# A change to a kernel

A Trainium2 kernel in Tile for eight cores. Each change is traced through the code before it is run; then its result is given, and at the end why.

## The reference

~~~python
import numpy as np
import jax
import jax.numpy as jnp
def _softmax(x, axis=-1):
    return jax.nn.softmax(x, axis=axis)
def _gelu(x):
    return jax.nn.gelu(x, approximate=True)
def _silu(x):
    return jax.nn.silu(x)
def _sigmoid(x):
    return jax.nn.sigmoid(x)
def _layernorm(x, axis=-1, eps=1e-05):
    m = jnp.mean(x, axis=axis, keepdims=True)
    v = jnp.var(x, axis=axis, keepdims=True)
    return (x - m) / jnp.sqrt(v + eps)
def _scatter_add(tgt, idx, src, axis=0):
    return tgt.at[idx].add(src)
def _segment_sum(src, seg, n):
    return jax.ops.segment_sum(src, seg, n)
kernel_name = 'mk_prb_d1_jaxref_r8_b68d18'
def setup_float32(seed: int=0):
    np.random.seed(seed)
    _w = jnp.asarray
    def _L0_attn_setup():
        import jax, jax.numpy as jnp
        import numpy as np
        INV_SQRT_M = 1.0 / np.sqrt(256.0).astype(np.float32)
        def _kernel_features(x, random_matrix):
            x_proj = jnp.einsum('bhsd,dm->bhsm', x, random_matrix)
            return (jax.nn.elu(x_proj) + 1.0) * INV_SQRT_M
        key = jax.random.key(0)
        ks = jax.random.split(key, 7)
        B, S, D, H, M = (4, 512, 128, 16, 32)
        hd = D // H
        std = 1.0 / np.sqrt(D)
        return {'x': jax.random.normal(ks[0], (B, S, D), jnp.float32), 'Wq': jax.random.normal(ks[1], (D, D), jnp.float32) * std, 'bq': jnp.zeros((D,), jnp.float32), 'Wk': jax.random.normal(ks[2], (D, D), jnp.float32) * std, 'bk': jnp.zeros((D,), jnp.float32), 'Wv': jax.random.normal(ks[3], (D, D), jnp.float32) * std, 'bv': jnp.zeros((D,), jnp.float32), 'Wo': jax.random.normal(ks[4], (D, D), jnp.float32) * std, 'bo': jnp.zeros((D,), jnp.float32), 'random_matrix': jax.random.normal(ks[5], (hd, M), jnp.float32)}
    _L0_attn_in = _L0_attn_setup()
    def _L0_ffn_setup():
        import jax, jax.numpy as jnp
        import numpy as np
        D = 128
        H = 512
        O = 128
        E = 8
        K = 2
        key = jax.random.key(0)
        ks = jax.random.split(key, 8)
        B, S = (2, 256)
        x = jax.random.normal(ks[0], (B, S, D), dtype=jnp.float32)
        s = 0.02
        Wr = jax.random.normal(ks[1], (D, E), dtype=jnp.float32) * s
        br = jnp.zeros((E,), dtype=jnp.float32)
        W1 = jax.random.normal(ks[2], (E, D, H), dtype=jnp.float32) * s
        b1 = jnp.zeros((E, H), dtype=jnp.float32)
        W2 = jax.random.normal(ks[3], (E, H, O), dtype=jnp.float32) * s
        b2 = jnp.zeros((E, O), dtype=jnp.float32)
        return {'x': x, 'Wr': Wr, 'br': br, 'W1': W1, 'b1': b1, 'W2': W2, 'b2': b2}
    _L0_ffn_in = _L0_ffn_setup()
    _d = {'L0_attn_x': _L0_attn_in['x'], 'L0_attn_Wq': _L0_attn_in['Wq'], 'L0_attn_bq': _L0_attn_in['bq'], 'L0_attn_Wk': _L0_attn_in['Wk'], 'L0_attn_bk': _L0_attn_in['bk'], 'L0_attn_Wv': _L0_attn_in['Wv'], 'L0_attn_bv': _L0_attn_in['bv'], 'L0_attn_Wo': _L0_attn_in['Wo'], 'L0_attn_bo': _L0_attn_in['bo'], 'L0_attn_random_matrix': _L0_attn_in['random_matrix'], 'L0_ffn_Wr': _L0_ffn_in['Wr'], 'L0_ffn_br': _L0_ffn_in['br'], 'L0_ffn_W1': _L0_ffn_in['W1'], 'L0_ffn_b1': _L0_ffn_in['b1'], 'L0_ffn_W2': _L0_ffn_in['W2'], 'L0_ffn_b2': _L0_ffn_in['b2']}
    _x0 = _d['L0_attn_x']
    _d['L0_attn_x'] = jax.random.normal(jax.random.fold_in(jax.random.key(0), 1), (16, 256, 128), dtype=_x0.dtype)
    del _x0
    return _d
def reference_float32(L0_attn_x, L0_attn_Wq, L0_attn_bq, L0_attn_Wk, L0_attn_bk, L0_attn_Wv, L0_attn_bv, L0_attn_Wo, L0_attn_bo, L0_attn_random_matrix, L0_ffn_Wr, L0_ffn_br, L0_ffn_W1, L0_ffn_b1, L0_ffn_W2, L0_ffn_b2):
    def _L0_attn_ref(x, Wq, bq, Wk, bk, Wv, bv, Wo, bo, random_matrix):
        import jax, jax.numpy as jnp
        import numpy as np
        INV_SQRT_M = 1.0 / np.sqrt(256.0).astype(np.float32)
        def _kernel_features(x, random_matrix):
            x_proj = jnp.einsum('bhsd,dm->bhsm', x, random_matrix)
            return (jax.nn.elu(x_proj) + 1.0) * INV_SQRT_M
        B, S, D = x.shape
        hd, M = random_matrix.shape
        H = D // hd
        q = (x @ Wq + bq).reshape(B, S, H, hd).transpose(0, 2, 1, 3)
        k = (x @ Wk + bk).reshape(B, S, H, hd).transpose(0, 2, 1, 3)
        v = (x @ Wv + bv).reshape(B, S, H, hd).transpose(0, 2, 1, 3)
        q_prime = _kernel_features(q, random_matrix)
        k_prime = _kernel_features(k, random_matrix)
        kv = jnp.einsum('bhsm,bhsd->bhmd', k_prime, v)
        k_sum = k_prime.sum(axis=2)
        out = jnp.einsum('bhsm,bhmd->bhsd', q_prime, kv)
        normalizer = jnp.einsum('bhsm,bhm->bhs', q_prime, k_sum)[..., None]
        normalizer = jnp.maximum(normalizer, 1e-06)
        out = out / normalizer
        out = out.transpose(0, 2, 1, 3).reshape(B, S, D)
        return out @ Wo + bo
    def _L0_ffn_ref(x, Wr, br, W1, b1, W2, b2):
        import jax, jax.numpy as jnp
        import numpy as np
        D = 128
        H = 512
        O = 128
        E = 8
        K = 2
        B, S, _ = x.shape
        T = B * S
        xf = x.reshape(T, D)
        logits = xf @ Wr + br
        topk_logits, topk_idx = jax.lax.top_k(logits, K)
        gates = jax.nn.softmax(topk_logits, axis=1)
        dense_gates = jnp.zeros((T, E), dtype=logits.dtype).at[jnp.arange(T)[:, None], topk_idx].set(gates)
        h = jax.nn.relu(jnp.einsum('td,edh->teh', xf, W1) + b1)
        y = jnp.einsum('teh,eho->teo', h, W2) + b2
        out = jnp.einsum('te,teo->to', dense_gates, y)
        return out.reshape(B, S, O)
    x = L0_attn_x
    xn = _layernorm(x, axis=-1)
    x = x + _L0_attn_ref(xn, L0_attn_Wq, L0_attn_bq, L0_attn_Wk, L0_attn_bk, L0_attn_Wv, L0_attn_bv, L0_attn_Wo, L0_attn_bo, L0_attn_random_matrix) + _L0_ffn_ref(xn, L0_ffn_Wr, L0_ffn_br, L0_ffn_W1, L0_ffn_b1, L0_ffn_W2, L0_ffn_b2)
    return x
_drawn_inputs = setup_float32
def setup_float32(seed=0):
    import zlib
    import numpy as np
    out = dict(_drawn_inputs(seed))
    spreads = {'L0_attn_bq': (0.0, 2.0),
     'L0_attn_bk': (0.0, 2.0),
     'L0_attn_bv': (0.0, 0.1),
     'L0_attn_bo': (0.0, 0.1),
     'L0_ffn_br': (0.0, 0.1),
     'L0_ffn_b1': (0.0, 0.382),
     'L0_ffn_b2': (0.0, 0.1)}
    factors = {'L0_attn_Wq': 3.366}
    for name, (base, spread) in spreads.items():
        noise = np.random.default_rng([zlib.crc32(name.encode()), seed]).standard_normal(out[name].shape)
        drawn = base * np.exp(spread * noise) if base else spread * noise
        out[name] = jnp.asarray(drawn.astype(out[name].dtype))
    for name, factor in factors.items():
        out[name] = (out[name] * factor).astype(out[name].dtype)
    return out
def setup_inputs():
    return {k: jnp.asarray(v).astype(jnp.bfloat16) for k, v in setup_float32(0).items()}
def reference(**inputs):
    out = reference_float32(**{k: v.astype(jnp.float32) for k, v in inputs.items()})
    return jax.tree.map(lambda v: v.astype(jnp.bfloat16), out)
~~~

## The kernel

This version passes the check below.

~~~python
import concourse.bass as bass
import concourse.tile as tile
from concourse import mybir
from concourse.libnrt import (
    PhysicalAddress,
    get_dma_mask_from_physical,
    logical_to_physical_core_id,
)
from concourse.kernels.custom_comms.operand import DstId, remote_transfer
ACT = mybir.ActivationFunctionType
OP = mybir.AluOpType
BF = mybir.dt.bfloat16
F32 = mybir.dt.float32
U16 = mybir.dt.uint16
ENG = mybir.EngineType
POOL = ENG.Pool
E = 8
ORDER = (
    "xn1.D tv.P lg0.P tq.P wf0.A ra0a.D warm.1 T1.P wt1.A ra0b.D dd0.A xT1.D k01.P wv.A ra0c.D k00.P "
    "rb0.D lg1.P ek01.A k10.P k11.P v.P ra1a.D ek00.A dg01.G gt0.P ra1b.D dg00.G sub1.D dd1.A gtc0.A "
    "dg03.G ra1c.D vx.A rb1.D warm.2 xg001.P dg02.G fm1.P xg001c.A sub3.G sk01.D warm.1 gt1.P wf1.A "
    "xg023.P gtc1.D u010.P sk00.D xg023c.A u011.P sub2.G q00.P r010.D r011.A q01.P u031.P sub4.D "
    "eq00.A u030.P sub5.G r031.D u020.P r030.A d010.P sq00.D d011.P eq01.A u021.P sub0.G d031.P "
    "r020.D r021.A u150.P d030.P sq01.D ek11.A d020.P d021.P ek10.A u000.P sk11.D u001.P r000.A "
    "kv0.P u151.P sk10.D sub7.G q11.P r001.A d000.P kvm0.D eq11.A kv1.P gx045.D d001.P nu0.P sub6.G "
    "kvm1.D u050.P sq11.D u071.P r050.A u051.P nc0.D u040.P r051.A gx13.G d050.P u041.P r040.A "
    "gx12.D u060.P r071.D gx14.G u131.P r041.A d040.P r150.D r131.A u130.P gx101.G u140.P r130.A "
    "u141.P r151.D aT0.P u070.P r140.A r141.D d071.P gx167.G ac0.A u120.P u101.P r070.D r120.A "
    "u110.P u121.P r101.D r110.A d041.P u061.P r121.A r060.D u100.P u161.P r100.A u171.P r061.D "
    "u170.P r161.A u160.P r171.D d060.P r160.A d061.P r170.D d051.P d070.P u111.P f0.D q10.P r111.A "
    "ao0.P d131.P eq10.A g0.D d151.P d171.P d111.P sq10.D d120.P d140.P d160.P nu1.P d101.P nc1.D "
    "d110.P d141.P d161.P d150.P d100.P aT1.P d170.P ac1.A d130.P d121.P ao1.P f1.D"
).split()
G_HALVES = {0, 1}
G_LOADS = ("W67", "G0b", "V45", "G1a", "G1b", "V67", "WO")
def input_shard_spec():
    return {"L0_attn_x": (("core_a", "core_b", "hbm"), None, None)}
def kernel(tc, ins, outs):
    nc = tc.nc
    x = ins["L0_attn_x"]
    out = outs[0]
    W1, W2 = ins["L0_ffn_W1"], ins["L0_ffn_W2"]
    b1, b2 = ins["L0_ffn_b1"], ins["L0_ffn_b2"]
    with (
        tc.sbuf_pool(name="const", bufs=1) as cp,
        tc.sbuf_pool(name="work", bufs=1) as wp,
        tc.sbuf_pool(name="hbuf", bufs=44) as hp,
        tc.psum_pool(name="bank", bufs=7) as pb,
        tc.psum_pool(name="acc", bufs=1) as pa,
        tc.manual_schedule(engines={ENG.PE, ENG.Activation, ENG.DVE, ENG.Pool, ENG.SP}),
    ):
        def bank():
            return pb.tile([128, 512], F32, name="bank")
        def ctile(name, shape, dt=BF):
            return cp.tile(shape, dt, name=name)
        x_sb = ctile("x_sb", [128, 2, 2, 128])
        wq, wk = ctile("wq", [128, 128]), ctile("wk", [128, 128])
        rrep = ctile("rrep", [128, 32])
        wrv, wrv2 = ctile("wrv", [128, 136]), ctile("wrv2", [128, 136])
        w1, w1b = ctile("w1", [128, E, 512]), ctile("w1b", [128, E, 512])
        w2 = ctile("w2", [128, E, 4, 128])
        wo, b2x = ctile("wo", [128, 128]), ctile("b2x", [128, 128])
        zero = ctile("zero", [128, 512])
        wt = [ctile(f"wt{n}", [128, 128]) for n in range(2)]
        gext = ctile("gext", [128, 4, 128])
        xn = ctile("xn", [128, 4, 128])
        vext = ctile("vext", [128, 4, 16, 9])
        every = [ctile(f"every{n}", [128, 8, w]) for n, w in enumerate((256, 256))]
        xT, gT, aT = ctile("xT", [128, 512]), ctile("gT", [128, 512]), ctile("aT", [128, 512])
        nc.vector.memset(zero[:], 0.0)
        nc.vector.memset(b2x[:], 0.0)
        nc.vector.memset(gext[:], 0.0)
        nc.vector.memset(gext[:, :, 8:9], 1.0)
        nc.vector.memset(xn[:, :, 127:128], 1.0)
        nc.vector.memset(vext[:, :, :, 8:9], 1.0)
        def load_w1(e0, n):
            es = slice(e0, e0 + n)
            nc.sync.dma_start(out=w1[0:127, es, :], in_=W1[es, 0:127, :].rearrange("e d h -> d e h"))
            nc.sync.dma_start(out=w1b[:, es, :], in_=W1[es, 127, :].partition_broadcast(128))
        def load_w2(e0, n):
            es = slice(e0, e0 + n)
            nc.sync.dma_start(out=w2[:, es], in_=W2[es].rearrange("e (p c) o -> p e c o", c=4))
        xv = x.rearrange("b (p i) d -> p b i d", i=2)
        nc.sync.dma_start(out=x_sb[:, 0], in_=xv[:, 0])
        nc.sync.dma_start(out=rrep[:], in_=ins["L0_attn_random_matrix"][:, :].partition_broadcast(16))
        nc.sync.dma_start(out=x_sb[:, 1], in_=xv[:, 1])
        nc.scalar.preload_act_table_set("natural_log_exp_and_others")
        nc.sync.dma_start(out=wk[:], in_=ins["L0_attn_Wk"][:, :])
        nc.sync.dma_start(out=wrv[:, 0:8], in_=ins["L0_ffn_Wr"][:, :])
        nc.sync.dma_start(out=wrv2[127:128, 0:8], in_=ins["L0_ffn_br"][None, :])
        nc.sync.dma_start(out=wq[:], in_=ins["L0_attn_Wq"][:, :])
        nc.sync.dma_start(out=wrv2[127:128, 8:136], in_=ins["L0_attn_bv"][None, :])
        load_w1(0, 1)
        load_w1(1, 1)
        load_w1(2, 2)
        load_w1(4, 2)
        load_w2(0, 2)
        load_w2(2, 2)
        ident = ctile("ident", [128, 128])
        nc.gpsimd.memset(ident[:], 1.0)
        nc.gpsimd.affine_select(out=ident[:], in_=ident[:], compare_op=OP.is_equal, fill=0.0, base=0, pattern=[[-1, 128]], channel_multiplier=1)
        nc.gpsimd.dma_start(out=wt[0][:, 127:128], in_=ins["L0_attn_bk"].rearrange("(p o) -> p o", o=1))
        nc.gpsimd.dma_start(out=wt[1][:, 127:128], in_=ins["L0_attn_bq"].rearrange("(p o) -> p o", o=1))
        smat = ctile("smat", [128, 128])
        nc.gpsimd.affine_select(out=smat[:], in_=ident[:], compare_op=OP.is_ge, fill=-1.0, base=126, pattern=[[0, 128]], channel_multiplier=-1)
        nc.gpsimd.dma_start(out=wrv[:, 8:136], in_=ins["L0_attn_Wv"][:, :])
        e127, epst, neg1 = ctile("e127", [128, 1], F32), ctile("epst", [128, 1], F32), ctile("neg1", [128, 1], F32)
        nc.gpsimd.memset(epst[:], 1e-5)
        nc.gpsimd.tensor_copy(e127[:], ident[:, 127:128])
        nc.gpsimd.memset(neg1[:], -1.0)
        bd = ctile("bd", [128, 16, 32])
        nc.gpsimd.affine_select(out=bd[:], in_=rrep[:].unsqueeze(1).broadcast_to([128, 16, 32]), compare_op=OP.is_ge, fill=0.0, base=0, pattern=[[-8, 16], [0, 32]], channel_multiplier=1)
        nc.gpsimd.affine_select(out=bd[:], in_=bd[:], compare_op=OP.is_ge, fill=0.0, base=7, pattern=[[8, 16], [0, 32]], channel_multiplier=-1)
        nc.gpsimd.dma_start(out=w1[127:128, :, :], in_=b1[:, :][None])
        iota8 = ctile("iota8", [128, 8], U16)
        nc.gpsimd.iota(iota8[:], pattern=[[1, 8]], base=0, channel_multiplier=0, allow_small_or_imprecise_dtypes=True)
        hm4 = ctile("hm4", [128, 4])
        nc.gpsimd.memset(hm4[:], 1.0)
        nc.gpsimd.affine_select(out=hm4[:], in_=hm4[:], compare_op=OP.is_ge, fill=0.0, base=0, pattern=[[-32, 4]], channel_multiplier=1)
        nc.gpsimd.affine_select(out=hm4[:], in_=hm4[:], compare_op=OP.is_ge, fill=0.0, base=31, pattern=[[32, 4]], channel_multiplier=-1)
        acc0 = pa.tile([128, 512], F32, name="acc")
        def warm(n):
            for _ in range(n):
                nc.tensor.matmul(acc0[:], lhsT=zero[:, 0:128], rhs=zero[:], start=True, stop=True)
        warm(7)
        xf = x_sb[:].rearrange("p b i d -> p (b i) d")
        st, mv, rs = ctile("st", [128, 4, 6], F32), ctile("mv", [128, 4, 2], F32), ctile("rs", [128, 4], F32)
        def sums(b):
            for t in (2 * b, 2 * b + 1):
                nc.vector.bn_stats(out=st[:, t, :], in_=xf[:, t, :])
        def stats(b):
            for t in (2 * b, 2 * b + 1):
                nc.vector.bn_aggr(out=mv[:, t, :], in_=st[:, t, :])
        def rstd(b):
            sl = slice(2 * b, 2 * b + 2)
            nc.scalar.activation(rs[:, sl], mv[:, sl, 1], ACT.Ln, bias=epst[:])
            nc.scalar.activation(rs[:, sl], rs[:, sl], ACT.Exp, scale=-0.5)
        def normalize(b):
            for t in (2 * b, 2 * b + 1):
                nc.vector.tensor_scalar(out=xn[:, t, 0:127], in0=xf[:, t, 0:127], scalar1=mv[:, t, 0:1], scalar2=rs[:, t : t + 1], op0=OP.subtract, op1=OP.mult)
        def transpose_x(pt, b):
            ptb = pt[:].bitcast(BF)
            for i in range(2):
                t = 2 * b + i
                nc.tensor.transpose(out=ptb[:, i * 128 : i * 128 + 128], in_=xn[:, t, :], identity=ident[:])
        def copy_xT(pt, b, act=False):
            (nc.scalar.copy if act else nc.vector.tensor_copy)(xT[:, b * 256 : b * 256 + 256], pt[:].bitcast(BF)[:, 0:256])
        def xs(t):
            return xT[:, t * 128 : t * 128 + 128]
        mx, mi = ctile("mx", [128, 4, 8], F32), ctile("mi", [128, 4, 8], U16)
        dd, dp = ctile("dd", [128, 4], F32), ctile("dp", [128, 4], F32)
        gm = ctile("gm", [128, 4, 2, 8], F32)
        kp, qp = ctile("kp", [128, 4, 512]), ctile("qp", [128, 2, 4, 256])
        wfold = [ctile(f"wf{n}", [128, 512]) for n in range(2)]
        G = ctile("G", [128, 2, E, 256])
        gdram = [nc.dram_tensor(f"gdram{b}", [8, 256], BF) for b in range(2)]
        xg = ctile("xg", [128, 2, E, 256])
        diag = ctile("diag", [128, 2, 2, E, 128])
        w1v = w1[:].rearrange("p e (h c) -> p e h c", c=4)
        vf = vext[:].rearrange("p t h d -> p t (h d)")
        kvm = ctile("kvm", [128, 2, 4, 4, 9])
        ans = [ctile(f"an{b}", [128, 2, 16, 8]) for b in range(2)]
        nm = [ctile(f"nm{b}", [128, 2, 16], F32) for b in range(2)]
        ob = [ctile(f"ob{b}", [128, 256]) for b in range(2)]
        ob0p = ctile("ob0p", [128, 256], F32)
        outv = out.rearrange("(r b) (p i) d -> b p r (i d)", b=2, i=2)
        P, H, accs = {}, {}, {0: acc0}
        DECOUPLE = True
        done = set()
        late = {n[1:3] for n in ORDER if n[0] == "m" and n[1].isdigit()}
        downs = [n for n in ORDER if n[0] == "d" and n[1] in "01" and n.endswith(".P")]
        if not DECOUPLE:
            downs += [n for n in ORDER if n == "ao0.P"]
        downs += [n for n in ORDER if n == "ao1.P"]
        downs.sort(key=ORDER.index)
        half = {n: 1 if n.startswith(("d1", "ao1")) else 0 for n in downs}
        firsts = {b: next(n for n in downs if half[n] == b) for b in range(2)}
        lasts = {b: [n for n in downs if half[n] == b][-1] for b in range(2)}
        def t_fm(n):
            P[f"fm{n}"] = p = bank()
            nc.tensor.matmul(p[:], lhsT=wt[n][:], rhs=bd[:].rearrange("p h m -> p (h m)"), start=True, stop=True)
        def t_wf(n):
            nc.scalar.activation(wfold[n][:], P[f"fm{n}"][:], ACT.Identity, bias=e127[:])
        def t_T1():
            P["T1"] = p = bank()
            transpose_x(p, 1)
        def t_xT1(act):
            copy_xT(P["T1"], 1, act)
        def t_tq():
            P["tq"] = p = bank()
            nc.tensor.matmul(p[:, 0:128], lhsT=wq[:], rhs=smat[:], start=True, stop=True)
        def t_wt1():
            nc.scalar.copy(wt[1][:, 0:127], P["tq"][:, 0:127])
        def t_tv():
            P["tv"] = p = bank()
            nc.tensor.matmul(p[:, 0:128], lhsT=smat[:], rhs=wrv[:, 8:136], start=True, stop=True)
        def t_wv(act):
            (nc.scalar.copy if act else nc.vector.tensor_copy)(wrv2[0:127, 8:136], P["tv"][0:127, 0:128])
        def t_lg(b):
            P[f"lg{b}"] = p = bank()
            for i in range(2):
                nc.tensor.matmul(p[:, i * 8 : i * 8 + 8], lhsT=xs(2 * b + i), rhs=wrv2[:, 0:8], start=True, stop=True)
        def t_ra(b, part):
            p = P[f"lg{b}"]
            sl = slice(2 * b, 2 * b + 2)
            if part == "a":
                for i in range(2):
                    nc.vector.max(out=mx[:, 2 * b + i, :], in_=p[:, i * 8 : i * 8 + 8])
                nc.vector.tensor_sub(dd[:, sl], mx[:, sl, 1], mx[:, sl, 0])
                return
            if part == "c":
                nc.vector.tensor_tensor(out=gm[:, sl], in0=iota8[:].unsqueeze(1).unsqueeze(1).broadcast_to([128, 2, 2, 8]), in1=mi[:, sl, 0:2].unsqueeze(3).broadcast_to([128, 2, 2, 8]), op=OP.is_equal)
                return
            for i in range(2):
                nc.vector.max_index(out=mi[:, 2 * b + i, :], in_max=mx[:, 2 * b + i, :], in_values=p[:, i * 8 : i * 8 + 8])
        def t_dd(b):
            sl = slice(2 * b, 2 * b + 2)
            nc.scalar.activation(dd[:, sl], dd[:, sl], ACT.Exp)
        def t_rb(b):
            sl = slice(2 * b, 2 * b + 2)
            nc.vector.tensor_scalar(out=dp[:, sl], in0=dd[:, sl], scalar1=1.0, scalar2=None, op0=OP.add)
            nc.vector.tensor_tensor(out=gm[:, sl, 1, :], in0=gm[:, sl, 1, :], in1=dd[:, sl].unsqueeze(2).broadcast_to([128, 2, 8]), op=OP.mult)
            nc.vector.reciprocal(dp[:, sl], dp[:, sl])
            nc.vector.tensor_add(gm[:, sl, 0, :], gm[:, sl, 0, :], gm[:, sl, 1, :])
            nc.vector.tensor_tensor(out=gext[:, sl, 0:8], in0=gm[:, sl, 0, :], in1=dp[:, sl].unsqueeze(2).broadcast_to([128, 2, 8]), op=OP.mult)
        def t_k(b, h):
            P[f"k{b}{h}"] = p = bank()
            nc.tensor.matmul(p[:], lhsT=xs(2 * b + h), rhs=wfold[0][:], start=True, stop=True)
        def t_q(b, h):
            P[f"q{b}{h}"] = p = bank()
            for j in range(2):
                g = 2 * h + j
                nc.tensor.matmul(p[:, j * 256 : j * 256 + 256], lhsT=wfold[1][:, g * 128 : g * 128 + 128], rhs=xT[:, b * 256 : b * 256 + 256], start=True, stop=True)
        def t_e(n):
            H["e" + n] = e = hp.tile([128, 512], BF, name="e")
            nc.scalar.activation(e[:], P[n][:], ACT.Exp, bias=neg1[:])
        def t_y(n):
            H["y" + n] = y = hp.tile([128, 512], BF, name="y")
            nc.scalar.activation(y[:], P[n][:], ACT.Relu, bias=neg1[:])
        def t_s(n, eng):
            b, h = int(n[1]), int(n[2])
            dst = kp[:, 2 * b + h, :] if n[0] == "k" else qp[:, b, 2 * h : 2 * h + 2, :].rearrange("p g t -> p (g t)")
            if "y" + n in H:
                eng.scalar_tensor_tensor(out=dst, in0=H["e" + n][:], scalar=1.0, in1=H["y" + n][:], op0=OP.min, op1=OP.add)
            else:
                eng.scalar_tensor_tensor(out=dst, in0=H["e" + n][:], scalar=1.0, in1=P[n][:], op0=OP.min, op1=OP.max)
        def t_v():
            P["v"] = p = bank()
            for t in range(4):
                nc.tensor.matmul(p[:, t * 128 : t * 128 + 128], lhsT=xs(t), rhs=wrv2[:, 8:136], start=True, stop=True)
        def t_vx():
            nc.scalar.copy(vext[:, :, :, 0:8], P["v"][:].rearrange("p (t h d) -> p t h d", t=4, d=8))
        def t_sub(e, eng):
            eng.tensor_sub(w1[0:127, e, :], w1[0:127, e, :], w1b[0:127, e, :])
        def t_dg(b, e):
            nc.gpsimd.affine_select(
                out=diag[:, b, :, e, :],
                in_=gext[:, 2 * b : 2 * b + 2, e : e + 1].broadcast_to([128, 2, 128]),
                compare_op=OP.is_equal, fill=0.0, base=0, pattern=[[0, 2], [-1, 128]], channel_multiplier=1,
            )
        def t_xg(n):
            b = int(n[2])
            P[n] = p = bank()
            for j, e in enumerate(map(int, n[3:])):
                for i in range(2):
                    o = j * 256 + i * 128
                    nc.tensor.matmul(p[:, o : o + 128], lhsT=xn[:, 2 * b + i, :], rhs=diag[:, b, i, e, :], start=True, stop=True)
        def t_xgc(n, act):
            b, e0, k = int(n[2]), int(n[3]), len(n) - 3
            src = P[n][:, 0 : k * 256].rearrange("p (e t) -> p e t", t=256)
            (nc.scalar.copy if act else nc.vector.tensor_copy)(xg[:, b, e0 : e0 + k, :], src)
        def t_gx(n, eng):
            b, e0, k = int(n[2]), int(n[3]), len(n) - 3
            eng.tensor_tensor(
                out=xg[:, b, e0 : e0 + k, :],
                in0=G[:, b, e0 : e0 + k, :],
                in1=xT[:, b * 256 : b * 256 + 256].unsqueeze(1).broadcast_to([128, k, 256]),
                op=OP.mult,
            )
        gated = {(int(n[2]), int(e)) for n in ORDER if n[:2] in ("gx", "xg") for e in n.split(".")[0].rstrip("c")[3:]}
        def t_u(b, e, h):
            P[f"u{b}{e}{h}"] = p = bank()
            src = xg[:, b, e, :] if (b, e) in gated else xT[:, b * 256 : b * 256 + 256]
            for j in range(2):
                nc.tensor.matmul(p[:, j * 256 : j * 256 + 256], lhsT=w1v[:, e, :, 2 * h + j], rhs=src, start=True, stop=True)
        def t_r(b, e, h, act):
            H[f"h{b}{e}{h}"] = r = hp.tile([128, 2, 256], BF, name="h")
            p = P[f"u{b}{e}{h}"][:].rearrange("p (c t) -> p c t", c=2)
            if act:
                nc.scalar.activation(r[:], p, ACT.Relu)
            elif (b, e) in gated or f"{b}{e}" in late:
                nc.vector.tensor_scalar(out=r[:], in0=p, scalar1=0.0, scalar2=None, op0=OP.max)
            else:
                nc.vector.scalar_tensor_tensor(out=r[:], in0=p, scalar=0.0, in1=G[:, b, e, :].unsqueeze(1).broadcast_to([128, 2, 256]), op0=OP.max, op1=OP.mult)
        def t_m(b, e, h, eng):
            r = H[f"h{b}{e}{h}"]
            eng.tensor_tensor(out=r[:], in0=r[:], in1=G[:, b, e, :].unsqueeze(1).broadcast_to([128, 2, 256]), op=OP.mult)
        def acc_mm(task, b, i, k, n, lhsT, rhs):
            nc.tensor.matmul(
                accs[b][:, i * 128 : i * 128 + 128], lhsT=lhsT, rhs=rhs,
                start=(task == firsts[b] and i == 0 and k == 0),
                stop=(task == lasts[b] and i == 1 and k == n - 1),
            )
        def t_d(task, b, e, h):
            if task == firsts[1]:
                accs[1] = pa.tile([128, 512], F32, name="acc")
            r = H[f"h{b}{e}{h}"]
            for i in range(2):
                for c in range(2):
                    acc_mm(task, b, i, c, 2, r[:, c, i * 128 : i * 128 + 128], w2[:, e, 2 * h + c, :])
        def t_gt(b):
            P[f"gt{b}"] = p = bank()
            for i in range(2):
                nc.tensor.transpose(out=p[:].bitcast(BF)[:, i * 128 : i * 128 + 128], in_=gext[:, 2 * b + i, :], identity=ident[:])
        def t_gtc(b, act):
            cols = slice(b * 256, b * 256 + 256)
            (nc.scalar.copy if act else nc.vector.tensor_copy)(gT[:, cols], P[f"gt{b}"][:].bitcast(BF)[:, 0:256])
            done.add(b)
            if not done >= G_HALVES:
                return
            for k in sorted(G_HALVES):
                nc.sync.dma_start(out=gdram[k][:, :], in_=gT[0:8, k * 256 : k * 256 + 256])
            for n in G_LOADS:
                if n[0] == "G":
                    k, e0 = int(n[1]), 4 * (n[2] == "b")
                    nc.sync.dma_start(out=G[:, k, e0 : e0 + 4], in_=gdram[k][e0 : e0 + 4, :].partition_broadcast(128))
                elif n == "W67":
                    load_w1(6, 2)
                elif n[0] == "V":
                    load_w2(int(n[1]), 2)
                else:
                    nc.sync.dma_start(out=wo[:], in_=ins["L0_attn_Wo"][:, :])
                    nc.sync.dma_start(out=b2x[0:8, :], in_=b2[:, :])
                    nc.sync.dma_start(out=b2x[8:9, :], in_=ins["L0_attn_bo"][None, :])
            done.clear()
        def t_kv(b):
            P[f"kv{b}"] = p = bank()
            for g in range(4):
                for i in range(2):
                    t = 2 * b + i
                    nc.tensor.matmul(p[:, g * 36 : g * 36 + 36], lhsT=kp[:, t, g * 128 : g * 128 + 128], rhs=vf[:, t, g * 36 : g * 36 + 36], start=(i == 0), stop=(i == 1))
        def t_kvm(b):
            nc.vector.tensor_tensor(
                out=kvm[:, b],
                in0=P[f"kv{b}"][:, 0:144].rearrange("p (n h d) -> p n h d", n=4, d=9),
                in1=hm4[:].unsqueeze(1).unsqueeze(3).broadcast_to([128, 4, 4, 9]),
                op=OP.mult,
            )
        def t_nu(b):
            P[f"nu{b}"] = p = bank()
            for i in range(2):
                for g in range(4):
                    o = i * 144 + g * 36
                    nc.tensor.matmul(p[:, o : o + 36], lhsT=qp[:, b, g, i * 128 : i * 128 + 128], rhs=kvm[:, b, g].rearrange("p h d -> p (h d)"), start=True, stop=True)
        def t_nc(b):
            pav = P[f"nu{b}"][:, 0:288].rearrange("p (i h d) -> p i h d", i=2, d=9)
            nc.vector.tensor_scalar(out=nm[b][:], in0=pav[:, :, :, 8], scalar1=256e-6, scalar2=None, op0=OP.max)
            nc.vector.reciprocal(nm[b][:], nm[b][:])
            nc.vector.tensor_tensor(out=ans[b][:], in0=pav[:, :, :, 0:8], in1=nm[b][:].unsqueeze(3).broadcast_to([128, 2, 16, 8]), op=OP.mult)
        def t_aT(b):
            P[f"aT{b}"] = p = bank()
            for i in range(2):
                nc.tensor.transpose(out=p[:].bitcast(BF)[:, i * 128 : i * 128 + 128], in_=ans[b][:, i].rearrange("p h d -> p (h d)"), identity=ident[:])
        def t_ac(b):
            nc.scalar.copy(aT[:, b * 256 : b * 256 + 256], P[f"aT{b}"][:].bitcast(BF)[:, 0:256])
        def t_ao(task, b):
            apart = DECOUPLE and b == 0
            if apart:
                P["ao0"] = p = bank()
            for i in range(2):
                sl = slice((2 * b + i) * 128, (2 * b + i) * 128 + 128)
                for k, (l, w) in enumerate(((gT, b2x), (aT, wo))):
                    if apart:
                        nc.tensor.matmul(p[:, i * 128 : i * 128 + 128], lhsT=l[:, sl], rhs=w[:], start=(k == 0), stop=(k == 1))
                    else:
                        acc_mm(task, b, i, k, 2, l[:, sl], w[:])
        def t_f(cc, b):
            xb = x_sb[:, b].rearrange("p i d -> p (i d)")
            if DECOUPLE and b == 0:
                nc.vector.tensor_tensor(out=ob0p[:], in0=accs[0][:, 0:256], in1=xb, op=OP.add)
                return
            nc.vector.tensor_tensor(out=ob[b][:], in0=accs[b][:, 0:256], in1=xb, op=OP.add)
            gather(cc, b)
        def t_g(cc, b):
            nc.vector.tensor_tensor(out=ob[0][:], in0=P["ao0"][:, 0:256], in1=ob0p[:], op=OP.add)
            gather(cc, 0)
        def gather(cc, b):
            near, far = cc.sems[2 * b], cc.sems[2 * b + 1]
            for arm in tc.SwitchCoreId([POOL, ENG.SP], n=256):
                base = arm.logical - arm.logical % 8
                phys = [logical_to_physical_core_id(base + r, arm.node_id_4, trn_type="TRN2") for r in range(8)]
                masks = [get_dma_mask_from_physical(p, phys[0]) for p in phys]
                r = arm.logical % 8
                if r == 0:
                    cc.wait_entry_barrier(synchronizes=[every[b][:]])
                    nc.sync.dma_start(out=outv[b, :, 0, :], in_=ob[b][:])
                    for sem, lo, hi in ((near, 1, 4), (far, 4, 8)):
                        cc.wait_inc(sem, sum(bin(m).count("1") for m in masks[lo:hi]), acquire=[every[b][:, lo:hi, :]])
                        nc.sync.dma_start(out=outv[b, :, lo:hi, :], in_=every[b][:, lo:hi, :])
                else:
                    dst = PhysicalAddress.from_phys(phys[0])
                    cc.remote_dma_fused([
                        remote_transfer(
                            dst_ids=[DstId(rid=dst.rid, pnc=dst.pnc)],
                            dma_engine_mask=masks[r],
                            remote_sem=(near if r < 4 else far).sem,
                            src=ob[b][:],
                            dst=every[b][:, r, :],
                        )
                    ])
        sums(0)
        stats(0)
        rstd(0)
        pt = bank()
        nc.tensor.matmul(pt[:, 0:128], lhsT=wk[:], rhs=smat[:], start=True, stop=True)
        nc.scalar.copy(wt[0][:, 0:127], pt[:, 0:127])
        pr = bank()
        nc.tensor.matmul(pr[:, 0:8], lhsT=smat[:], rhs=wrv[:, 0:8], start=True, stop=True)
        sums(1)
        stats(1)
        rstd(1)
        normalize(0)
        nc.vector.tensor_copy(wrv2[0:127, 0:8], pr[0:127, 0:8])
        px = bank()
        transpose_x(px, 0)
        t_fm(0)
        copy_xT(px, 0)
        def run(cc, task):
            n, eng = task.split(".")
            act = eng == "A"
            if n == "warm":
                warm(int(eng))
            elif n[:2] == "xg":
                t_xgc(n[:-1], act) if n[-1] == "c" else t_xg(n)
            elif n[:2] in ("ra", "rb", "dd", "dg", "gx", "wf", "wt", "wv", "tq", "tv", "gt", "kv", "nu", "nc", "aT", "ac", "ao", "fm", "lg", "T1", "xT", "xn", "vx"):
                if n[:2] == "ra":
                    t_ra(int(n[2]), n[3])
                elif n in ("wv", "xT1"):
                    TASKS[n](act)
                elif n in ("tq", "tv", "wt1", "T1", "vx"):
                    TASKS[n]()
                elif n[:2] == "gx":
                    t_gx(n, nc.gpsimd if eng == "G" else nc.vector)
                elif n[:3] == "gtc":
                    t_gtc(int(n[3]), act)
                elif n[:2] == "xn":
                    normalize(1)
                elif n[:2] == "dg":
                    t_dg(int(n[2]), int(n[3]))
                elif n[:2] == "ao":
                    t_ao(task, int(n[2]))
                elif n[:3] == "kvm":
                    t_kvm(int(n[3]))
                else:
                    TASKS[n[:2]](int(n[2:]))
            elif n[:3] == "sub":
                t_sub(int(n[3]), nc.vector if eng == "D" else nc.gpsimd)
            elif n == "v":
                t_v()
            elif n[0] in "kq":
                TASKS[n[0]](int(n[1]), int(n[2]))
            elif n[0] == "s":
                t_s(n[1:], nc.gpsimd if eng == "G" else nc.vector)
            elif n[0] in "ey":
                TASKS[n[0]](n[1:])
            elif n[0] == "u":
                t_u(int(n[1]), int(n[2]), int(n[3]))
            elif n[0] == "m":
                t_m(int(n[1]), int(n[2]), int(n[3]), nc.gpsimd if eng == "G" else nc.vector)
            elif n[0] == "r":
                t_r(int(n[1]), int(n[2]), int(n[3]), act)
            elif n[0] == "d":
                t_d(task, int(n[1]), int(n[2]), int(n[3]))
            elif n[0] == "f":
                t_f(cc, int(n[1]))
            elif n[0] == "g":
                t_g(cc, 0)
        TASKS = dict(gt=t_gt, tq=t_tq, tv=t_tv, wv=t_wv, wt1=t_wt1, T1=t_T1, xT1=t_xT1, vx=t_vx,
                     rb=t_rb, dd=t_dd, wf=t_wf, kv=t_kv, nu=t_nu, nc=t_nc, aT=t_aT, ac=t_ac, fm=t_fm, lg=t_lg,
                     k=t_k, q=t_q, e=t_e, y=t_y)
        split = next(k for k, n in enumerate(ORDER) if n in downs)
        for n in ORDER[:split]:
            run(None, n)
        with tc.collective(replica_groups=[list(range(8))], shared_outs=[ev[:] for ev in every], sems=4) as cc:
            for n in ORDER[split:]:
                run(cc, n)
~~~

## The check

Each version is built for the chip and then run in the instruction-level simulator with its race detector on. The run must end, and the outputs must be finite and agree with the reference within bounds. A version can fail by a data race, a semaphore race, a deadlock, NaN or inf, wrong values, a read of memory that it has not written, or a refusal by the build. The simulator fills memory that was never written with NaN and refuses most reads of bytes that still belong to an earlier tile. Tile gives a tile its slot at its first write; tiles of one tag take their slots in the order in which the code first writes them, while other ready work may be reordered; a deadlock over slots is found when the kernel is built. The race detector takes semaphore waits and drains, with what follows from them, as order. Queue order serves between TensorE's matmuls and transposes, except in the row-tile case below; on another engine it does not order a compute instruction's write after an earlier compute instruction's read, whatever the distance. It also counts as data races, when nothing orders them, two engines on one PSUM bank and 32-partition quadrant, reads included; two matmuls from different row tiles of one tiling mode into one bank and quadrant; and two Pool instructions in which different Q7 cores both read or both write the same 16 partitions, the cores being counted from each operand's start partition. A wait on an engine's compute instruction covers its earlier compute instructions. Most reads of SBUF or PSUM bytes last written under another tensor's name are refused, padding included.

## Change 1, to the kernel above

~~~diff
--- before.py
+++ after.py
@@ -14,9 +14,10 @@
 U16 = mybir.dt.uint16
 ENG = mybir.EngineType
 POOL = ENG.Pool
+EU = 2.718281828459045
 E = 8
 ORDER = (
-    "xn1.D tv.P lg0.P tq.P wf0.A ra0a.D warm.1 T1.P wt1.A ra0b.D dd0.A xT1.D k01.P wv.A ra0c.D k00.P "
+    "tv.P lg0.P tq.P wf0.A ra0a.D warm.1 T1.P wt1.A ra0b.D dd0.A xT1.D k01.P wv.A ra0c.D k00.P "
     "rb0.D lg1.P ek01.A k10.P k11.P v.P ra1a.D ek00.A dg01.G gt0.P ra1b.D dg00.G sub1.D dd1.A gtc0.A "
     "dg03.G ra1c.D vx.A rb1.D warm.2 xg001.P dg02.G fm1.P xg001c.A sub3.G sk01.D warm.1 gt1.P wf1.A "
     "xg023.P gtc1.D u010.P sk00.D xg023c.A u011.P sub2.G q00.P r010.D r011.A q01.P u031.P sub4.D "
@@ -82,16 +83,16 @@
             nc.sync.dma_start(out=w2[:, es], in_=W2[es].rearrange("e (p c) o -> p e c o", c=4))
         xv = x.rearrange("b (p i) d -> p b i d", i=2)
         nc.sync.dma_start(out=x_sb[:, 0], in_=xv[:, 0])
+        nc.sync.dma_start(out=x_sb[:, 1], in_=xv[:, 1])
         nc.sync.dma_start(out=rrep[:], in_=ins["L0_attn_random_matrix"][:, :].partition_broadcast(16))
-        nc.sync.dma_start(out=x_sb[:, 1], in_=xv[:, 1])
         nc.scalar.preload_act_table_set("natural_log_exp_and_others")
         nc.sync.dma_start(out=wk[:], in_=ins["L0_attn_Wk"][:, :])
         nc.sync.dma_start(out=wrv[:, 0:8], in_=ins["L0_ffn_Wr"][:, :])
         nc.sync.dma_start(out=wrv2[127:128, 0:8], in_=ins["L0_ffn_br"][None, :])
         nc.sync.dma_start(out=wq[:], in_=ins["L0_attn_Wq"][:, :])
+        nc.sync.dma_start(out=wrv[:, 8:136], in_=ins["L0_attn_Wv"][:, :])
         nc.sync.dma_start(out=wrv2[127:128, 8:136], in_=ins["L0_attn_bv"][None, :])
-        load_w1(0, 1)
-        load_w1(1, 1)
+        load_w1(0, 2)
         load_w1(2, 2)
         load_w1(4, 2)
         load_w2(0, 2)
@@ -103,11 +104,9 @@
         nc.gpsimd.dma_start(out=wt[1][:, 127:128], in_=ins["L0_attn_bq"].rearrange("(p o) -> p o", o=1))
         smat = ctile("smat", [128, 128])
         nc.gpsimd.affine_select(out=smat[:], in_=ident[:], compare_op=OP.is_ge, fill=-1.0, base=126, pattern=[[0, 128]], channel_multiplier=-1)
-        nc.gpsimd.dma_start(out=wrv[:, 8:136], in_=ins["L0_attn_Wv"][:, :])
-        e127, epst, neg1 = ctile("e127", [128, 1], F32), ctile("epst", [128, 1], F32), ctile("neg1", [128, 1], F32)
+        e127, epst = ctile("e127", [128, 1], F32), ctile("epst", [128, 1], F32)
         nc.gpsimd.memset(epst[:], 1e-5)
-        nc.gpsimd.tensor_copy(e127[:], ident[:, 127:128])
-        nc.gpsimd.memset(neg1[:], -1.0)
+        nc.gpsimd.tensor_scalar(out=e127[:], in0=ident[:, 127:128], scalar1=EU, scalar2=None, op0=OP.mult)
         bd = ctile("bd", [128, 16, 32])
         nc.gpsimd.affine_select(out=bd[:], in_=rrep[:].unsqueeze(1).broadcast_to([128, 16, 32]), compare_op=OP.is_ge, fill=0.0, base=0, pattern=[[-8, 16], [0, 32]], channel_multiplier=1)
         nc.gpsimd.affine_select(out=bd[:], in_=bd[:], compare_op=OP.is_ge, fill=0.0, base=7, pattern=[[8, 16], [0, 32]], channel_multiplier=-1)
@@ -180,7 +179,7 @@
             P[f"fm{n}"] = p = bank()
             nc.tensor.matmul(p[:], lhsT=wt[n][:], rhs=bd[:].rearrange("p h m -> p (h m)"), start=True, stop=True)
         def t_wf(n):
-            nc.scalar.activation(wfold[n][:], P[f"fm{n}"][:], ACT.Identity, bias=e127[:])
+            nc.scalar.activation(wfold[n][:], P[f"fm{n}"][:], ACT.Identity, bias=e127[:], scale=EU)
         def t_T1():
             P["T1"] = p = bank()
             transpose_x(p, 1)
@@ -233,17 +232,11 @@
                 nc.tensor.matmul(p[:, j * 256 : j * 256 + 256], lhsT=wfold[1][:, g * 128 : g * 128 + 128], rhs=xT[:, b * 256 : b * 256 + 256], start=True, stop=True)
         def t_e(n):
             H["e" + n] = e = hp.tile([128, 512], BF, name="e")
-            nc.scalar.activation(e[:], P[n][:], ACT.Exp, bias=neg1[:])
-        def t_y(n):
-            H["y" + n] = y = hp.tile([128, 512], BF, name="y")
-            nc.scalar.activation(y[:], P[n][:], ACT.Relu, bias=neg1[:])
-        def t_s(n, eng):
+            nc.scalar.activation(e[:], P[n][:], ACT.Exp, scale=1.0 / EU)
+        def t_s(n):
             b, h = int(n[1]), int(n[2])
             dst = kp[:, 2 * b + h, :] if n[0] == "k" else qp[:, b, 2 * h : 2 * h + 2, :].rearrange("p g t -> p (g t)")
-            if "y" + n in H:
-                eng.scalar_tensor_tensor(out=dst, in0=H["e" + n][:], scalar=1.0, in1=H["y" + n][:], op0=OP.min, op1=OP.add)
-            else:
-                eng.scalar_tensor_tensor(out=dst, in0=H["e" + n][:], scalar=1.0, in1=P[n][:], op0=OP.min, op1=OP.max)
+            nc.vector.scalar_tensor_tensor(out=dst, in0=H["e" + n][:], scalar=EU, in1=P[n][:], op0=OP.min, op1=OP.max)
         def t_v():
             P["v"] = p = bank()
             for t in range(4):
@@ -354,7 +347,7 @@
                     nc.tensor.matmul(p[:, o : o + 36], lhsT=qp[:, b, g, i * 128 : i * 128 + 128], rhs=kvm[:, b, g].rearrange("p h d -> p (h d)"), start=True, stop=True)
         def t_nc(b):
             pav = P[f"nu{b}"][:, 0:288].rearrange("p (i h d) -> p i h d", i=2, d=9)
-            nc.vector.tensor_scalar(out=nm[b][:], in0=pav[:, :, :, 8], scalar1=256e-6, scalar2=None, op0=OP.max)
+            nc.vector.tensor_scalar(out=nm[b][:], in0=pav[:, :, :, 8], scalar1=256e-6 * EU * EU, scalar2=None, op0=OP.max)
             nc.vector.reciprocal(nm[b][:], nm[b][:])
             nc.vector.tensor_tensor(out=ans[b][:], in0=pav[:, :, :, 0:8], in1=nm[b][:].unsqueeze(3).broadcast_to([128, 2, 16, 8]), op=OP.mult)
         def t_aT(b):
@@ -413,17 +406,18 @@
         rstd(0)
         pt = bank()
         nc.tensor.matmul(pt[:, 0:128], lhsT=wk[:], rhs=smat[:], start=True, stop=True)
-        nc.scalar.copy(wt[0][:, 0:127], pt[:, 0:127])
         pr = bank()
         nc.tensor.matmul(pr[:, 0:8], lhsT=smat[:], rhs=wrv[:, 0:8], start=True, stop=True)
         sums(1)
         stats(1)
         rstd(1)
+        nc.scalar.copy(wt[0][:, 0:127], pt[:, 0:127])
         normalize(0)
         nc.vector.tensor_copy(wrv2[0:127, 0:8], pr[0:127, 0:8])
         px = bank()
         transpose_x(px, 0)
         t_fm(0)
+        normalize(1)
         copy_xT(px, 0)
         def run(cc, task):
             n, eng = task.split(".")
@@ -459,9 +453,7 @@
                 t_v()
             elif n[0] in "kq":
                 TASKS[n[0]](int(n[1]), int(n[2]))
-            elif n[0] == "s":
-                t_s(n[1:], nc.gpsimd if eng == "G" else nc.vector)
-            elif n[0] in "ey":
+            elif n[0] in "es":
                 TASKS[n[0]](n[1:])
             elif n[0] == "u":
                 t_u(int(n[1]), int(n[2]), int(n[3]))
@@ -477,7 +469,7 @@
                 t_g(cc, 0)
         TASKS = dict(gt=t_gt, tq=t_tq, tv=t_tv, wv=t_wv, wt1=t_wt1, T1=t_T1, xT1=t_xT1, vx=t_vx,
                      rb=t_rb, dd=t_dd, wf=t_wf, kv=t_kv, nu=t_nu, nc=t_nc, aT=t_aT, ac=t_ac, fm=t_fm, lg=t_lg,
-                     k=t_k, q=t_q, e=t_e, y=t_y)
+                     k=t_k, q=t_q, e=t_e, s=t_s)
         split = next(k for k, n in enumerate(ORDER) if n in downs)
         for n in ORDER[:split]:
             run(None, n)
~~~

### Trace

1. Hunks in diff order.
 - `EU = 2.718281828459045`: a new module constant.
 - `ORDER` loses its first entry, `xn1.D`.
 - The `x_sb[:, 1]` load moves ahead of `rrep`; both stay on SP.
 - The load of `wrv[:, 8:136]` moves from Pool to SP. `load_w1(0, 1)` and `load_w1(1, 1)` become `load_w1(0, 2)`.
 - `neg1` goes, and `e127` is written by a Pool `tensor_scalar` with `EU`.
 - `t_wf` gains `scale=EU`.
 - `t_e` loses its bias and gains `scale=1.0 / EU`. `t_y` goes, and `t_s` keeps one form on DVE with `scalar=EU`.
 - The `t_nc` floor becomes `256e-6 * EU * EU`.
 - The ACT copy into `wt[0]` moves after `rstd(1)`; `normalize(1)` moves before `copy_xT(px, 0)`.
 - The dispatch merges `e` and `s`; `TASKS` gets `s=t_s` and loses `y`.

2. Names. Does any line still reach `neg1`, `t_y` or the old `t_s(n, eng)`? `neg1` was read only by the `bias=neg1[:]` lines in `t_e` and `t_y`, and both are gone. `ORDER` has no entry starting with `y`. The s entries are sk01, sk00, sq00, sq01, sk11, sk10, sq11, sq10, all `.D`, so fixing `nc.vector` changes no engine. For `sk01`, `n[:2]` is "sk", which is not in the long tuple. `n[:3] == "sub"` fails, `n[0] in "kq"` fails, and `n[0] in "es"` calls `t_s("k01")`. `sub1` is caught before that branch. `ek01` calls `t_e("k01")`. Dispatch is complete.

3. Algebra of the fold. `xn[:, :, 127:128]` is 1.0, so row 127 of `xT` is the constant row. ScalarE computes `func(scale * in + bias)`, as the Trainium skill's page "ScalarE: Activation LUTs" states. So `wfold` is EU·fm, plus EU on row 127, because `e127` is EU at partition 127 and 0 elsewhere. The k and q matmuls then give P = EU·(z + 1), with z the projection. `t_e` gives exp(P/EU) = exp(z + 1) = EU·exp(z).

4. `t_s` at sample values. At z = -2, e is 0.368 and P is -2.718; min with EU is 0.368, and max with P is 0.368 = EU·exp(-2). At z = 0 both sides are 2.718. At z = 3, e is 54.6, cut to 2.718; P is 10.87 = EU·4. The result is EU·(elu(z) + 1) in every range, so no branch picks the wrong operand.

5. Does the extra factor cancel? `kp` and `qp` both come through `t_s`, so each carries EU. `kv` includes the ones column `vext[:, :, :, 8:9]`, so numerators and k-sums carry EU. `nu` multiplies by `qp`, so columns 0 to 8 all carry EU². `t_nc` divides columns 0:8 by column 8, floored at 256e-6·EU². The reference features carry 1/16 each, so its floor of 1e-6 corresponds to 256e-6·EU² here. Both halves use the same functions: b = 0 and b = 1 read the same two `wfold` tiles, written by `wf0` and `wf1`. The factor cancels.

6. Range and precision. The largest exponent rises by one, and exp is held as bf16, which has fp32 range. An excessive value would be cut by the min with EU rather than multiplied. The query projections have a spread of roughly ten to fifteen plus bias, so an exponent near 88 is far in the tail. Scaling before bf16 rounding leaves relative error of the same size on `wfold`, `kp` and `qp`; the PSUM sums stay fp32. This leaves a small numeric risk, with nothing systematic.

7. Legality of the `e127` write. The input is SBUF bf16 `[128, 1]`, the output SBUF fp32 `[128, 1]`, the scalar an immediate, the engine Pool; no PSUM is involved. `ident` was written by the Pool `memset` and `affine_select`; Tile tracks that dependency as it did for `tensor_copy`. All operands start at partition 0, so each Q7 core stays on its own 16 partitions. `wf0` and `wf1` on ACT read `e127`, a cross-engine dependency that Tile waits for. The ACT forms also fit: `scale` as an immediate beside a pointer bias, and Exp without a bias as in `rstd`. `t_s` still has one PSUM input, P, with `e` in SBUF.

8. Moved loads. Who writes `wrv[:, 8:136]` before `tv` reads it as `rhs`? The SP `dma_start`, under the same tile name, earlier in code than `t_tv`; its bytes are disjoint from `wrv[:, 0:8]`, which the `pr` matmul reads. Both sides are bf16, so no cast is asked of the SP queue. SP is also a legal issuer for the plain load; the DMA page of the Trainium skill assigns casts and accumulates to GpSimd, not plain loads. The `x_sb` reorder touches disjoint slices.

9. `load_w1(0, 2)`: `es` is slice(0, 2); it writes `w1[0:127, 0:2, :]` and `w1b[:, 0:2, :]`, the union of the two former pairs. `load_w1(2, 2)` uses the same shapes. The Pool `b1` load goes to partition 127, so it overlaps none of the 0:127 rows. `sub1` waits for the combined load; timing only.

10. Startup order, tested for a cycle. DVE: sums 0, stats 0, sums 1, stats 1, normalize 0, `wrv2` copy, normalize 1, `copy_xT`. ACT: rstd 0, rstd 1, `wt[0]` copy. PE: `pt`, `pr`, two transposes, `fm0`. rstd 1 needs stats 1, which is ahead of anything DVE waits on from PE. The `wt[0]` copy needs `pt`, whose operands are a load and `smat`. normalize 1 needs rstd 1. `fm0` needs the `wt[0]` copy and nothing behind it in these queues. Every edge points backwards, so the queues drain.

11. PSUM slots. The first writes stay pt, pr, px, fm0, tv, lg0, tq, then T1 as the eighth, which under `bufs=7` needs a released slot, such as pt's. The reader of pt is the ACT copy, moved later but still before T1 in code and free of any T1 dependency. `acc` is separate. No cycle over slots appears.

12. Moved write of `xn`. normalize 1 writes `xn[:, 2:4, 0:127]`; the transposes in flight read t = 0 and 1, disjoint bytes. `T1` follows with a tracked wait. `mv`, `rs` and `x_sb[:, 1]` are all written first. Removing `xn1.D` therefore loses no writer and repeats none.

13. Weighing. No access lacks a writer or an order, the scaling cancels, and no queue cycle appears. The riskiest new access is the Pool-written `e127` feeding the scaled fold; the matching `scale=EU` in `t_wf` closes it, with `256e-6 * EU * EU` closing the divide. What remains is slight rounding risk and acceptance of the Pool `tensor_scalar`. The forecast is a pass.

Verdict before the run: it passes the check (chance of passing: 90 in 100).

### Result

The version produced NaN or inf.

~~~text
concourse.bass_interp.WorkerFailure: Worker process crashed during simulation: 3 (exit code 1)
Worker 3 raised bass_rust.NonfiniteError: dt.float32@bank_359_set:[[512, 128], [1, 512]]_acted has 1 nonfinite elements, 0.00152587890625%
~~~

## Trying a fix

Worker 3's message names a bank of `[128, 512]` float32, with one element in 65536 nonfinite after the activation. Likely this is `t_e` on a q bank: `ACT.Exp` with `scale=1.0 / EU` evaluates exp(z + 1), where the old `bias=neg1[:]` gave exp(z). Float32 overflows just above 88.7, and infinity is raised before the min in `t_s` can cut it, contrary to step 6. `L0_attn_Wq` carries the factor 3.366; with eight terms per projection and bias spread 2.0, the q tail can reach 88. The k projections lack that factor and should stay far below. Without a bias, e times exp(z) forces the larger exponent, so q needs unscaled features and its -1 bias back; k can keep the fold, leaving one factor EU for the floor in `t_nc`.

~~~diff
--- before.py
+++ after.py
@@ -106,4 +106,7 @@
         nc.gpsimd.affine_select(out=smat[:], in_=ident[:], compare_op=OP.is_ge, fill=-1.0, base=126, pattern=[[0, 128]], channel_multiplier=-1)
         e127, epst = ctile("e127", [128, 1], F32), ctile("epst", [128, 1], F32)
+        one127, neg1 = ctile("one127", [128, 1], F32), ctile("neg1", [128, 1], F32)
+        nc.gpsimd.tensor_copy(one127[:], ident[:, 127:128])
+        nc.gpsimd.memset(neg1[:], -1.0)
         nc.gpsimd.memset(epst[:], 1e-5)
         nc.gpsimd.tensor_scalar(out=e127[:], in0=ident[:, 127:128], scalar1=EU, scalar2=None, op0=OP.mult)
@@ -180,5 +183,8 @@
             nc.tensor.matmul(p[:], lhsT=wt[n][:], rhs=bd[:].rearrange("p h m -> p (h m)"), start=True, stop=True)
         def t_wf(n):
-            nc.scalar.activation(wfold[n][:], P[f"fm{n}"][:], ACT.Identity, bias=e127[:], scale=EU)
+            if n == 0:
+                nc.scalar.activation(wfold[n][:], P[f"fm{n}"][:], ACT.Identity, bias=e127[:], scale=EU)
+            else:
+                nc.scalar.activation(wfold[n][:], P[f"fm{n}"][:], ACT.Identity, bias=one127[:])
         def t_T1():
             P["T1"] = p = bank()
@@ -233,9 +239,13 @@
         def t_e(n):
             H["e" + n] = e = hp.tile([128, 512], BF, name="e")
-            nc.scalar.activation(e[:], P[n][:], ACT.Exp, scale=1.0 / EU)
+            if n[0] == "k":
+                nc.scalar.activation(e[:], P[n][:], ACT.Exp, scale=1.0 / EU)
+            else:
+                nc.scalar.activation(e[:], P[n][:], ACT.Exp, bias=neg1[:])
         def t_s(n):
             b, h = int(n[1]), int(n[2])
             dst = kp[:, 2 * b + h, :] if n[0] == "k" else qp[:, b, 2 * h : 2 * h + 2, :].rearrange("p g t -> p (g t)")
-            nc.vector.scalar_tensor_tensor(out=dst, in0=H["e" + n][:], scalar=EU, in1=P[n][:], op0=OP.min, op1=OP.max)
+            cap = EU if n[0] == "k" else 1.0
+            nc.vector.scalar_tensor_tensor(out=dst, in0=H["e" + n][:], scalar=cap, in1=P[n][:], op0=OP.min, op1=OP.max)
         def t_v():
             P["v"] = p = bank()
@@ -348,5 +358,5 @@
         def t_nc(b):
             pav = P[f"nu{b}"][:, 0:288].rearrange("p (i h d) -> p i h d", i=2, d=9)
-            nc.vector.tensor_scalar(out=nm[b][:], in0=pav[:, :, :, 8], scalar1=256e-6 * EU * EU, scalar2=None, op0=OP.max)
+            nc.vector.tensor_scalar(out=nm[b][:], in0=pav[:, :, :, 8], scalar1=256e-6 * EU, scalar2=None, op0=OP.max)
             nc.vector.reciprocal(nm[b][:], nm[b][:])
             nc.vector.tensor_tensor(out=ans[b][:], in0=pav[:, :, :, 0:8], in1=nm[b][:].unsqueeze(3).broadcast_to([128, 2, 16, 8]), op=OP.mult)
~~~

The q path again computes exp((z + 1) - 1) from an unscaled bf16 fold, as in the passing kernel, so its exponent regains the lost unit. Numerator and normalizer both carry one EU from `kp`, which cancels. Two `[128, 1]` tiles and two Pool writes are added, tracked like their former versions. The remaining risks are a k exponent above 88, which its smaller spread makes improbable, or a later fault that the stop concealed. Chance of passing: 92 in 100.

The patched version passed the check.

The pass bears out that the overflow lay in q: k still evaluates exp(z + 1) and stays finite. The patch cures the fault for these inputs; on a chip it was not run. It gives up the fold and the bias-free Exp for q and restores two constant tiles; a q argument z above about 88.7 would still overflow. "q needs unscaled features" is too strong: an argument clamped before Exp would also do.

## Why change 1 failed

The rule comes from the message: an ACT result with a nonfinite fp32 element stops the run, whatever later instructions do with it. What protected these lines before was `bias=neg1[:]`: it took off the 1 that the constant row adds, so Exp saw z itself. The bf16 rounding of the scaled `wfold` moves z a little too (share not run).

On a chip, only the checker objects: `scalar=EU` with `op0=OP.min` turns the inf into EU before `op1=OP.max` takes P, so the stored feature is finite (not run).

The trace in hindsight. Step 6 went wrong. It saw that "The largest exponent rises by one", then set the matter aside with "an exponent near 88 is far in the tail" and "cut by the min with EU". The first rests on a spread of "roughly ten to fifteen plus bias" that was never carried to the widest column or set against the number of features; the second holds for the stored value but not for the run, which also stops on an inf in an intermediate ACT result.

The printed inputs allow the estimate. Scaled `Wq` gives q a spread near 3.4, `bq` adds 2, so about 3.9; eight terms of `random_matrix` give roughly 11. A column with a larger norm, say 4.5, gives about 17.6, so for it 88 is about five spreads; each column of `random_matrix` serves 16·256·16, some 65 thousand, of the 16·256·512 query features. That does not rule out an argument near 88, and `t_e` puts no clamp before Exp.

Step 13 repeated the error by naming `e127` the riskiest new access and calling the remainder "slight rounding risk"; the new risk was the argument of Exp. Steps 2, 5, 10 and 11 hold on recount.

To carry over. When a refactor adds a constant to the argument of an unclamped Exp, estimate the largest argument from the input generator against about 88.7. A later min does not help where the check refuses inf in the intermediate.
